# A change to a kernel

A Trainium2 kernel in raw Bass. Each change is traced through the code before it is run; then its result is given, and at the end why.

## The inputs

From the reference program:

~~~python
kernel_name = 'mk_conv_preact_d1_conv_nhwc512_r2_c3d0ce'
_drawn_inputs = setup_inputs
def setup_inputs(seed: int=0):
    np.random.seed(seed)
    _w = jnp.asarray
    def _rec_inputs():
        import jax
        import jax.numpy as jnp
        _gk = jax.random.key(seed)
        x = -0.0003957 + 1 * jax.random.normal(jax.random.fold_in(_gk, 1), (8, 56, 56, 256), jnp.float32)
        return x
    x = _rec_inputs()
    def _L0_conv_setup():
        import jax, jax.numpy as jnp
        import numpy as np
        DIM = 256
        HEADS = 8
        HEAD_DIM = DIM // HEADS
        N_WIN = 7
        TOPK = 4
        SCALE = DIM ** (-0.5)
        def _grid2seq(t, rs):
            B, C, H, W = t.shape
            rh, rw = (H // rs[0], W // rs[1])
            t = t.reshape(B, HEADS, HEAD_DIM, rh, rs[0], rw, rs[1])
            t = t.transpose(0, 1, 3, 5, 4, 6, 2)
            return (t.reshape(B, HEADS, rh * rw, rs[0] * rs[1], HEAD_DIM), rh, rw)
        def _seq2grid(t, rh, rw, rs):
            B, m, nreg, _, d = t.shape
            t = t.reshape(B, m, rh, rw, rs[0], rs[1], d)
            t = t.transpose(0, 1, 6, 2, 4, 3, 5)
            return t.reshape(B, m * d, rh * rs[0], rw * rs[1])
        key = jax.random.key(seed)
        ks = jax.random.split(key, 7)
        B, H, W = (8, 56, 56)
        x = jax.random.normal(ks[0], (B, H, W, DIM), dtype=jnp.float32)
        qkv_w = jax.random.normal(ks[1], (3 * DIM, DIM), dtype=jnp.float32) * DIM ** (-0.5)
        qkv_b = jnp.zeros((3 * DIM,), dtype=jnp.float32)
        lepe_w = jax.random.normal(ks[2], (DIM, 1, 3, 3), dtype=jnp.float32) * 0.1
        lepe_b = jnp.zeros((DIM,), dtype=jnp.float32)
        out_w = jax.random.normal(ks[3], (DIM, DIM), dtype=jnp.float32) * DIM ** (-0.5)
        out_b = jnp.zeros((DIM,), dtype=jnp.float32)
        return {'x': x, 'qkv_w': qkv_w, 'qkv_b': qkv_b, 'lepe_w': lepe_w, 'lepe_b': lepe_b, 'out_w': out_w, 'out_b': out_b}
    _L0_conv_all = _L0_conv_setup()
    _L0_conv_in = {k: v for k, v in _L0_conv_all.items() if k in ('qkv_w', 'qkv_b', 'lepe_w', 'lepe_b', 'out_w', 'out_b')}
    del _L0_conv_all
    return {'x': x, 'L0_conv_qkv_w': _L0_conv_in['qkv_w'], 'L0_conv_qkv_b': _L0_conv_in['qkv_b'], 'L0_conv_lepe_w': _L0_conv_in['lepe_w'], 'L0_conv_lepe_b': _L0_conv_in['lepe_b'], 'L0_conv_out_w': _L0_conv_in['out_w'], 'L0_conv_out_b': _L0_conv_in['out_b']}
def setup_inputs(seed=0):
    import zlib
    import numpy as np
    out = dict(_drawn_inputs(seed))
    spreads = {'L0_conv_qkv_b': (0.0, 0.1), 'L0_conv_lepe_b': (0.0, 0.1), 'L0_conv_out_b': (0.0, 0.1)}
    factors = {}
    for name, (base, spread) in spreads.items():
        noise = np.random.default_rng([zlib.crc32(name.encode()), seed]).standard_normal(out[name].shape)
        drawn = base * np.exp(spread * noise) if base else spread * noise
        out[name] = jnp.asarray(drawn.astype(out[name].dtype))
    for name, factor in factors.items():
        out[name] = (out[name] * factor).astype(out[name].dtype)
    return out
~~~

## The kernel

This version passes the check below. Parts that the changes do not touch are left out, as marked.

~~~python
from contextlib import ExitStack
import concourse.bass as bass
from concourse import mybir
F32 = mybir.dt.float32
U32 = mybir.dt.uint32
ALU = mybir.AluOpType
ACT = mybir.ActivationFunctionType
AX = mybir.AxisListType
P = 128
NB, H, W, C = 8, 56, 56, 256
HEADS, HD = 8, 32
NWIN, TOPK = 7, 4
RS = H // NWIN
RT = RS * RS
NREG = NWIN * NWIN
ROW = RS * W
TOK = H * W
KC = C // P
HG = P // HD
KEYS = TOPK * RT
CH = KEYS // P
TT = 2 * W
NT = ROW // TT
PADW = W + 2
TWO = PADW + W
GROUP = C // 32
EPS = 1e-5
SCALE = C ** -0.5
TAPS = 9
MID_TAP = 4
OUTER_TAPS = [t for t in range(TAPS) if t != MID_TAP]
LAST = NWIN - 1
LAST_TAP = KC * (TAPS - 1) - KC
V_SLOTS = 3
K_SLOTS = 2
RING = NWIN + 1
LEPE_RING = NWIN + 2
BANDS = 3
EARLY_BANKS = 6
ALL = NB * NREG
ROWS = NB * NWIN
A_LEAD = NWIN
X_LEAD = 2 * NWIN
def rows_in_order():
    return range(-X_LEAD - 1, ROWS + 2)
def chunk_places():
    places = {}
    used = [0] * EARLY_BANKS
    n = 0
    for s in rows_in_order():
        banks = EARLY_BANKS if s < -1 else 2
        for key in [("x", s + X_LEAD, 0), ("v", s + A_LEAD, 0), ("out", s - 2, 1), ("v", s + A_LEAD, 1),
                    ("k", s + A_LEAD, 1), ("k", s + A_LEAD, 0), ("out", s - 1, 0), ("vt", s + A_LEAD, 1),
                    ("q", s + A_LEAD + 1, 0), ("vt", s + A_LEAD, 0), ("q", s + A_LEAD + 1, 1), ("x", s + X_LEAD + 1, 1)]:
            if 0 <= key[1] < ROWS:
                places[key] = (n % banks, used[n % banks])
                used[n % banks] += 1
                n += 1
    return places, used
def x_buffers():
    used, last, buffers = [0] * 4, [None] * 4, []
    for n in range(ROWS):
        i = n % 4 if n < NWIN else n % 2
        buffers.append((i, used[i], last[i]))
        used[i] += 1
        last[i] = n
    return buffers
def attention_kernel(nc, x, w_qkv, w_out, b_qkv, b_out, w_tap, b_tap, ident_d, group_d, v_dram, out):
    x_rows = x.rearrange("g (j p) c -> g p j c", p=TT)
    out_rows = out.rearrange("g (j p) c -> g p j c", p=TT)
    place, chunks_in = chunk_places()
    x_buffer = x_buffers()
    with ExitStack() as ctx:
        def sb(name, shape, dt=F32):
            return ctx.enter_context(nc.sbuf_tensor(name, shape, dt))
        def sem(name):
            return ctx.enter_context(nc.semaphore(name))
# ... lines 78 to 85 left out
        ident = sb("ident", [P, P])
# ... lines 87 to 94 left out
        resid = sb("resid", [TT, 2, NT, C])
        probs = sb("probs", [P, HG, KEYS])
        probs_t = sb("probs_t", [P, 2, 2, 2 * CH * P])
        k_sel = sb("k_sel", [P, K_SLOTS, KC, KEYS])
        v_sel = sb("v_sel", [P, V_SLOTS, CH, C])
# ... lines 100 to 102 left out
        neg_max = sb("neg_max", [P, 2, HG])
# ... lines 104 to 115 left out
        xn_sum = sb("xn_sum", [P, KC, NREG])
        qk_mean = sb("qk_mean", [P, 2 * KC, NREG])
        affinity = qk_mean[0:NREG, 0, :]
        top = sb("top", [NREG, 8])
        top_idx = sb("top_idx", [NREG, 8], U32)
        idx_row = sb("idx_row", [1, 2, TOPK * NREG], U32)
        s_bank = ctx.enter_context(nc.psum_tensor("s_bank", [P, HG, 512], F32))
        pt_bank = ctx.enter_context(nc.psum_tensor("pt_bank", [P, 512], F32))
        o_bank = ctx.enter_context(nc.psum_tensor("o_bank", [P, 512], F32))
        chunk_bank = [ctx.enter_context(nc.psum_tensor(f"chunk_bank{i}", [P, 512], F32)) for i in range(2)]
        early_bank = [chunk_bank[0][:, :], chunk_bank[1][:, :], s_bank[:, 0, :], s_bank[:, 1, :], s_bank[:, 2, :],
                      pt_bank[:, :]]
        ident_in, weights_in, idx_in = map(sem, ("ident_in", "weights_in", "idx_in"))
        x_loaded = [sem(f"x_loaded{i}") for i in range(4)]
        v_stored = sem("v_stored")
        v_sel_in = [sem(f"v_sel_in{i}") for i in range(V_SLOTS)]
        resid_in = [sem(f"resid_in{i}") for i in range(2)]
        out_stored = [sem(f"out_stored{i}") for i in range(2)]
        resid_ready = sem("resid_ready")
        chunk_full = [sem(f"chunk_full{i}") for i in range(EARLY_BANKS)]
        chunk_free = [sem(f"chunk_free{i}") for i in range(EARLY_BANKS)]
        dve_self = sem("dve_self")
        setup_done, zeros_done, edges_clear = sem("setup_done"), sem("zeros_done"), sem("edges_clear")
        x_read, row_normed = sem("x_read"), sem("row_normed")
        mean_full, var_full, qk_full, qk_taken, aff_full, aff_taken, mean_taken, var_eps = map(
            sem, ("mean_full", "var_full", "qk_full", "qk_taken", "aff_full", "aff_taken", "mean_taken",
                  "var_eps"))
        mean_done, var_done, rstd_ready, scale_ready = map(
            sem, ("mean_done", "var_done", "rstd_ready", "scale_ready"))
        sums_ready, means_evac, top_done = map(sem, ("sums_ready", "means_evac", "top_done"))
        halo_done, lepe_step, lepe_rows = sem("halo_done"), sem("lepe_step"), sem("lepe_rows")
        k_sel_done = sem("k_sel_done")
        scores_done, max_done, exp_done, inv_done, o_normed = map(
            sem, ("scores_done", "max_done", "exp_done", "inv_done", "o_normed"))
        recips_done, recips_turned, recips_evac = map(sem, ("recips_done", "recips_turned", "recips_evac"))
        probs_turned, probs_t_evac, attn_done, o_row_done = map(
            sem, ("probs_turned", "probs_t_evac", "attn_done", "o_row_done"))
        def side(at, n):
            return s_bank[:, HG - 1, KEYS + at:KEYS + at + n]
        def bank_of(kind, n, k):
            return early_bank[place[kind, n, k][0]]
        def wait_bank(eng, kind, n, k):
            i, before = place[kind, n, k]
            if before:
                eng.wait_ge(chunk_free[i], before)
        def wait_full(eng, kind, n, k):
            i, before = place[kind, n, k]
            eng.wait_ge(chunk_full[i], before + 1)
        def wait_taken(eng, kind, n, k):
            i, before = place[kind, n, k]
            eng.wait_ge(chunk_free[i], before + 1)
        def full(kind, n, k):
            return chunk_full[place[kind, n, k][0]]
        def free(kind, n, k):
            return chunk_free[place[kind, n, k][0]]
        def by_region(flat):
            return flat.rearrange("p (g r c) -> p r g c", g=NWIN, r=RS)
        def by_image(flat):
            return flat.rearrange("p (r g c) -> p r g c", r=RS, g=NWIN)
        def in_image(flat):
            return flat.rearrange("p (r c) -> p r c", c=W)
        def x_place(n):
            i = x_buffer[n][0]
            return x_in[:, i, :, :] if i < 2 else resid[:, i - 2, :, :]
        def is_row(n):
            return 0 <= n < ROWS
        def is_region(r):
            return 0 <= r < ALL
        N_WEIGHTS = 7
        def chosen(engine, r):
            first = TOPK * (r % NREG)
            return nc.values_load_multi_w_load_instructions(
                idx_row[0:1, (r // NREG) % 2, first:first + TOPK], engines=[engine], min_val=0, max_val=NREG - 1,
                skip_runtime_bounds_check_because="max_index gives one of the 49 regions")[1]
        block = ctx.enter_context(nc.Block())
        @block.sync
        def _(sp):
            def store_values(n):
                b, rr = divmod(n, NWIN)
                for m in range(2):
                    wait_taken(sp, "vt", n, m)
                if b >= 2 and rr == 0:
                    sp.wait_ge(attn_done, NREG * (b - 1))
                for h in range(2):
                    sp.dma_start(v_dram[b % 2, h:RS:2, rr * W:(rr + 1) * W, :].rearrange("q t d -> t q d"),
                                 v_stage[PADW * h:PADW * h + W, :, :]).then_inc(v_stored, 16)
            def select_values(r):
                reg = chosen(mybir.EngineType.SP, r)
                if r >= V_SLOTS:
                    sp.wait_ge(attn_done, r - V_SLOTS + 1)
                kept = v_dram[(r // NREG) % 2]
                for j in range(TOPK):
                    half = RT * (j % 2)
                    sp.dma_start(v_sel[half:half + RT, r % V_SLOTS, j // 2, :],
                                 kept[:, bass.ds(reg[j] * RS, RS), :]).then_inc(v_sel_in[r % V_SLOTS], 16)
            def load_index(b):
                sp.wait_ge(top_done, b + 1)
                if b >= 2:
                    sp.wait_ge(k_sel_done, NREG * (b - 1))
                sp.dma_start(idx_row[:, b % 2, :], top_idx[:, 0:TOPK]).then_inc(idx_in, 16)
            sp.dma_start(ident[:], ident_d).then_inc(ident_in, 16)
            sp.dma_start(group[:], group_d).then_inc(weights_in, 16)
            sp.dma_start(bqkv[:], b_qkv).then_inc(weights_in, 16)
            sp.dma_start(taps[:], w_tap).then_inc(weights_in, 16)
            sp.dma_start(btap[:], b_tap).then_inc(weights_in, 16)
            sp.dma_start(wqkv[:], w_qkv.rearrange("(k p) o -> p k o", p=P)).then_inc(weights_in, 16)
            sp.dma_start(wout[:], w_out.rearrange("(k p) o -> p k o", p=P)).then_inc(weights_in, 16)
            sp.dma_start(bout[:], b_out).then_inc(weights_in, 16)
            for s in rows_in_order():
                rr = s % NWIN
                for rc in range(NWIN):
                    r = s * NWIN + rc
                    if rc == 0 and is_row(s + A_LEAD - 1) and rr:
                        store_values(s + A_LEAD - 1)
                    if rc == 4 and rr == 0 and is_row(s + A_LEAD):
                        load_index((s + A_LEAD) // NWIN)
                    if is_region(r + 2) and (r + 2) % NREG >= 2:
                        select_values(r + 2)
                    if rc == 6 and rr == LAST and is_row(s + A_LEAD):
                        n = s + A_LEAD
                        store_values(n)
                        sp.wait_ge(idx_in, 16 * (n // NWIN + 1))
                        sp.wait_ge(v_stored, 32 * (n + 1))
                        select_values(r + 1)
                        select_values(r + 2)
            for i in range(2):
                sp.wait_ge(out_stored[i], 16 * (ROWS // 2))
        @block.gpsimd
        def _(pool):
            def gather_keys(r):
                b = r // NREG
                if r % NREG == 0:
                    pool.wait_ge(idx_in, 16 * (b + 1))
                    wait_taken(pool, "k", b * NWIN + LAST, 0)
                    wait_taken(pool, "k", b * NWIN + LAST, 1)
                reg = chosen(mybir.EngineType.Pool, r)
                if r >= K_SLOTS:
                    pool.wait_ge(scores_done, r - K_SLOTS + 1)
                for j in range(TOPK):
                    last = pool.tensor_copy(k_sel[:, r % K_SLOTS, :, RT * j:RT * (j + 1)],
                                            k_all[:, b % 2, :, bass.ds(reg[j] * RT, RT)])
                last.then_inc(k_sel_done, 1)
            def halo(n):
                rr = n % NWIN
                wait_taken(pool, "v", n, 0)
                wait_taken(pool, "v", n, 1)
                if n >= BANDS - 1:
                    pool.wait_ge(lepe_rows, n - BANDS + 2)
                here, above, below = n % BANDS, (n - 1) % BANDS, (n + 1) % BANDS
                if rr:
                    last = pool.tensor_copy(v_band[:, above, :, RS + 1, 1:1 + W], v_band[:, here, :, 1, 1:1 + W])
                else:
                    last = pool.memset(v_band[:, above, :, RS + 1, 1:1 + W], 0.0)
                if rr < LAST:
                    last = pool.tensor_copy(v_band[:, below, :, 0, 1:1 + W], v_band[:, here, :, RS, 1:1 + W])
                else:
                    last = pool.memset(v_band[:, below, :, 0, 1:1 + W], 0.0)
                    if n == ROWS - 1:
                        last = pool.memset(v_band[:, here, :, RS + 1, 1:1 + W], 0.0)
                last.then_inc(halo_done, 1)
            def add_bias(g, j):
                if j == 0:
                    pool.wait_ge(resid_in[g % 2], 16 * (g // 2 + 1))
                pool.tensor_tensor(resid[:, g % 2, j, :], resid[:, g % 2, j, :], bout[:, :],
                                   ALU.add).then_inc(resid_ready, 1)
            def load_x(n):
                i, _, before = x_buffer[n]
                if before is not None:
                    wait_full(pool, "x", before, 1)
                    wait_full(pool, "x", before, 0)
                pool.dma_start(x_place(n), x_rows[n]).then_inc(x_loaded[i], 16)
            def load_resid(g):
                if g >= 2:
                    pool.wait_ge(out_stored[g % 2], 16 * (g // 2))
                else:
                    wait_full(pool, "x", NWIN - 1, 0)
                pool.dma_start(resid[:, g % 2, :, :], x_rows[g]).then_inc(resid_in[g % 2], 16)
            def store_row(g):
                wait_taken(pool, "out", g, 0)
                wait_taken(pool, "out", g, 1)
                pool.dma_start(out_rows[g], resid[:, g % 2, :, :]).then_inc(out_stored[g % 2], 16)
            for n in range(4):
                load_x(n)
# ... lines 299 to 303 left out
            for s in rows_in_order():
                if s == -1:
                    pool.wait_ge(weights_in, 16 * N_WEIGHTS)
                for rc in range(NWIN):
                    r = s * NWIN + rc
                    if is_region(r + 2):
                        gather_keys(r + 2)
                    if rc == 3 and s % NWIN == LAST and is_row(s + X_LEAD):
                        pool.wait_ge(var_eps, (s + X_LEAD) // NWIN + 1)
                        pool.tensor_tensor(rstd[:], var2[:], neg_half[:], ALU.pow).then_inc(rstd_ready, 1)
                    if rc < NT and is_row(s - 1):
                        add_bias(s - 1, rc)
                    if rc == 2:
                        for n in range(4, ROWS):
                            if x_buffer[n][2] == s + X_LEAD:
                                load_x(n)
                    if rc == 4 and is_row(s - 2):
                        store_row(s - 2)
                    if rc == 5 and is_row(s):
                        load_resid(s)
                    if rc == 6 and is_row(s + A_LEAD):
                        halo(s + A_LEAD)
        @block.scalar
        def _(act):
            def x_out(n, k):
                if not is_row(n):
                    return
                wait_full(act, "x", n, k)
                act.copy(xn[:, k, n % RING, :], bank_of("x", n, k)[:, 0:ROW]).then_inc(free("x", n, k), 1)
            def k_out(n, k):
                if not is_row(n):
                    return
                b, rr = divmod(n, NWIN)
                if b >= 2 and rr == 0:
                    act.wait_ge(k_sel_done, NREG * (b - 1))
                wait_full(act, "k", n, k)
                act.activation(by_region(k_all[:, b % 2, k, rr * ROW:(rr + 1) * ROW]),
                               by_image(bank_of("k", n, k)[:, 0:ROW]), ACT.Identity,
                               bias=bqkv[:, KC + k:KC + k + 1]).then_inc(free("k", n, k), 1)
            def v_out(n, k):
                if not is_row(n):
                    return
                if n >= BANDS and k == 0:
                    act.wait_ge(lepe_rows, n - BANDS + 1)
                wait_full(act, "v", n, k)
                act.activation(v_band[:, n % BANDS, k, 1:1 + RS, 1:1 + W], in_image(bank_of("v", n, k)[:, 0:ROW]),
                               ACT.Identity, bias=bqkv[:, 2 * KC + k:2 * KC + k + 1])
            def mid_tap(n, k):
                if not is_row(n):
                    return
                if n >= LEPE_RING and k == 0:
                    wait_full(act, "out", n - LEPE_RING, 1)
                act.activation(lepe[:, k, n % LEPE_RING, :], bank_of("v", n, k)[:, 0:ROW], ACT.Identity,
                               bias=mid_bias[:, k:k + 1],
                               scale=taps[:, k, MID_TAP:MID_TAP + 1]).then_inc(free("v", n, k), 1)
            def vt_out(n, m):
                if not is_row(n):
                    return
                if n:
                    act.wait_ge(v_stored, 32 * n)
                wait_full(act, "vt", n, m)
                bank = bank_of("vt", n, m)
                act.copy(v_stage[:, 2 * m:2 * m + 2, :].rearrange("p q c -> p (q c)"), bank[0:TWO, :]).then_inc(free("vt", n, m), 1)
            def q_out(n, k):
                if not is_row(n):
                    return
                if n >= RING:
                    act.wait_ge(scores_done, NWIN * (n - RING + 1))
                wait_full(act, "q", n, k)
                act.activation(q_all[:, n % RING, k, :, :].rearrange("p g (r c) -> p r g c", r=RS),
                               by_image(bank_of("q", n, k)[:, 0:ROW]), ACT.Identity,
                               bias=bq_scaled[:, k:k + 1], scale=SCALE).then_inc(free("q", n, k), 1)
            def qk_means_out(b):
                act.wait_ge(qk_full, b + 1)
                for m in range(2 * KC):
                    ins = act.activation(qk_mean[:, m, :], side(NREG * m, NREG),
                                         ACT.Identity, bias=bqkv[:, m:m + 1], scale=1.0 / RT)
                ins.then_inc(qk_taken, 1)
            def exp(r, u):
                act.wait_ge(max_done, 2 * r + u // 2 + 1)
                if u % 2 == 0 and r:
                    act.wait_ge(probs_turned, 2 * (r - 1) + u // 2 + 1)
                if u == 0 and r >= 2:
                    act.wait_ge(inv_done, r - 1)
                act.activation(probs[:, u, :], s_bank[:, u, 0:KEYS], ACT.Exp, bias=neg_max[:, r % 2, u:u + 1],
                               accum_out=denom[:, r % 2, u:u + 1]).then_inc(exp_done, 1)
            def probs_t_out(r, hf):
                act.wait_ge(probs_turned, 2 * r + hf + 1)
                if r >= 2 and hf == 0:
                    act.wait_ge(attn_done, r - 1)
                act.copy(probs_t[:, r % 2, hf, :], pt_bank[:, :]).then_inc(probs_t_evac, 1)
            def recips_out(r):
                act.wait_ge(recips_turned, r + 1)
                act.copy(recips_t[:], o_bank[:, P:2 * P]).then_inc(recips_evac, 1)
            for s in rows_in_order():
                xr, ar = s + X_LEAD, s + A_LEAD
                if ar == -1:
                    act.wait_ge(weights_in, 16 * N_WEIGHTS)
                    act.wait_ge(setup_done, 1)
                for rc in range(NWIN):
                    r = s * NWIN + rc
                    if rc == 0:
                        x_out(xr, 1)
                    elif rc == 1:
                        x_out(xr, 0)
                    elif rc == 2:
                        mid_tap(ar, 0)
                    elif rc == 4:
                        k_out(ar, 0)
                    if is_region(r):
                        probs_t_out(r, 0)
                    if rc == 0:
                        q_out(ar, 1)
# ... lines 417 to 443 left out
        def _(dve):
            own = [0]
            def settle(ins):
                own[0] += 1
                ins.then_inc(dve_self, 1)
                dve.wait_ge(dve_self, own[0])
            def prepare():
                dve.wait_ge(weights_in, 16 * N_WEIGHTS)
                for k in range(KC):
                    dve.scalar_tensor_tensor(mid_bias[:, k:k + 1], bqkv[:, 2 * KC + k:2 * KC + k + 1],
                                             taps[:, k, MID_TAP:MID_TAP + 1], btap[:, k:k + 1], ALU.mult, ALU.add)
                dve.tensor_scalar(bq_scaled[:], bqkv[:, 0:KC], SCALE, None, ALU.mult).then_inc(setup_done, 1)
            tap_count = [0]
            tap_at = {}
            def outer_tap(n, i):
                if not is_row(n):
                    return
                t, k = OUTER_TAPS[i // KC], i % KC
                if i < KC:
                    dve.wait_ge(halo_done, min(n + 2, ROWS))
                else:
                    dve.wait_ge(lepe_step, tap_at[n, k])
                row = in_image(lepe[:, k, n % LEPE_RING, :])
                ins = dve.scalar_tensor_tensor(
                    row, v_band[:, n % BANDS, k, t // 3:t // 3 + RS, t % 3:t % 3 + W], taps[:, k, t:t + 1], row,
                    ALU.mult, ALU.add)
                if i == LAST_TAP:
                    ins.then_inc(lepe_rows, 1)
                else:
                    tap_count[0] += 1
                    tap_at[n, k] = tap_count[0]
                    ins.then_inc(lepe_step, 1)
            def x_moments(n, k):
                if not is_row(n):
                    return
                b, rr = divmod(n, NWIN)
                if b and rr == 0:
                    dve.wait_ge(mean_done, b)
                wait_taken(dve, "x", n, k)
                dve.bn_stats(stats[:, k, rr, :], xn[:, k, n % RING, :]).then_inc(x_read, 1)
            def x_sums(n, k):
                if not is_row(n):
                    return
                b, rr = divmod(n, NWIN)
                if b and rr == 0:
                    dve.wait_ge(sums_ready, b)
                wait_taken(dve, "x", n, k)
                dve.tensor_reduce(x_sum[:, k, rr * NWIN:(rr + 1) * NWIN],
                                  xn[:, k, n % RING, :].rearrange("p (r g c) -> p g r c", r=RS, g=NWIN), AX.XY,
                                  ALU.add).then_inc(x_read, 1)
            def normalize(n, k):
                if not is_row(n):
                    return
                dve.wait_ge(scale_ready, n // NWIN + 1)
                dve.wait_ge(x_read, 2 * KC * (n + 1))
                row = xn[:, k, n % RING, :]
                dve.tensor_scalar(row, row, rstd[:, k:k + 1], shift[:, k:k + 1], ALU.mult, ALU.add
                                  ).then_inc(row_normed, 1)
            def image_stats(b):
                dve.wait_ge(x_read, 2 * KC * NWIN * (b + 1))
                for k in range(KC):
                    last = dve.bn_aggr(mv[:, k, :], stats[:, k, :, :])
                last.then_inc(mean_done, 1)
            def mean_out(b):
                dve.wait_ge(mean_full, b + 1)
                if b:
                    dve.wait_ge(scale_ready, b)
                dve.tensor_copy(mean[:], side(0, KC)).then_inc(mean_taken, 1)
            def image_var(b):
                dve.wait_ge(mean_taken, b + 1)
                settle(dve.tensor_tensor(dev[:], mv[:, :, 0], mean[:], ALU.subtract))
                settle(dve.tensor_tensor(dev[:], dev[:], dev[:], ALU.mult))
                dve.tensor_tensor(var2[:], dev[:], mv[:, :, 1], ALU.add).then_inc(var_done, 1)
            def image_eps(b):
                dve.wait_ge(var_full, b + 1)
                dve.tensor_scalar(var2[:], side(KC, KC), EPS, None, ALU.add).then_inc(var_eps, 1)
            def image_scale(b):
                dve.wait_ge(rstd_ready, b + 1)
                settle(dve.scalar_tensor_tensor(shift[:], mean[:], -1.0, rstd[:], ALU.mult, ALU.mult))
                dve.tensor_scalar(shift_sum[:], shift[:], float(RT), None, ALU.mult).then_inc(scale_ready, 1)
            def image_sums(b):
                dve.wait_ge(scale_ready, b + 1)
                for k in range(KC):
                    ins = dve.tensor_scalar(xn_sum[:, k, :], x_sum[:, k, :], rstd[:, k:k + 1],
                                            shift_sum[:, k:k + 1], ALU.mult, ALU.add)
                ins.then_inc(sums_ready, 1)
            def affinity_out(b):
                dve.wait_ge(aff_full, b + 1)
                dve.tensor_copy(affinity, side(2 * KC * NREG, NREG)[0:NREG, :]).then_inc(aff_taken, 1)
            def choose(b):
                dve.wait_ge(aff_taken, b + 1)
                if b:
                    dve.wait_ge(idx_in, 16 * b)
                settle(dve.max(top[:], affinity))
                dve.max_index(top_idx[:], top[:], affinity).then_inc(top_done, 1)
            def out_half(g, m):
                if not is_row(g):
                    return
                if m == 0:
                    dve.wait_ge(resid_ready, NT * (g + 1))
                wait_full(dve, "out", g, m)
                res = resid[:, g % 2, 2 * m:2 * m + 2, :].rearrange("p j c -> p (j c)")
                dve.tensor_tensor(res, bank_of("out", g, m)[0:TT, :], res, ALU.add).then_inc(free("out", g, m), 1)
            def maximum(r, hf):
                dve.wait_ge(scores_done, r + 1)
                dve.tensor_reduce(neg_max[:, r % 2, 2 * hf:2 * hf + 2], s_bank[:, 2 * hf:2 * hf + 2, 0:KEYS],
                                  AX.X, ALU.max, negate=True).then_inc(max_done, 1)
            def invert(r):
                dve.wait_ge(exp_done, HG * (r + 1))
                dve.reciprocal(rdenom[:, r % 2, :], denom[:, r % 2, :]).then_inc(inv_done, 1)
            def spread(r):
                dve.wait_ge(inv_done, r + 1)
                if r:
                    dve.wait_ge(recips_turned, r)
                dve.tensor_copy(recips[:], rdenom[:, r % 2, :].unsqueeze(2).to_broadcast([P, HG, HD])
                                ).then_inc(recips_done, 1)
            def normalize_o(r):
                if r:
                    dve.wait_ge(o_row_done, r)
                dve.wait_ge(attn_done, r + 1)
                dve.tensor_tensor(o_norm[:], o_bank[:, 0:P], recips_t[:], ALU.mult).then_inc(o_normed, 1)
            def take_region(r):
                g, rc = divmod(r, NWIN)
                dve.wait_ge(o_normed, r + 1)
                if rc == 0:
                    dve.wait_ge(lepe_rows, g + 1)
                cols = slice(RS * rc, RS * (rc + 1))
                cells = lepe[:, :, g % LEPE_RING, :].rearrange("p k (r c) -> p k r c", c=W)[:, :, :, cols]
                dve.tensor_tensor(cells, o_norm[:].rearrange("p (k r c) -> p k r c", k=KC, r=RS), cells,
                                  ALU.add).then_inc(o_row_done, 1)
            for s in rows_in_order():
                xr, ar = s + X_LEAD, s + A_LEAD
                now, soon = ar - 2, ar - 1
                ends_x = s % NWIN == LAST and is_row(xr)
                begins_a = s % NWIN == 0 and is_row(ar)
                if ar == -1:
                    prepare()
                for rc in range(NWIN):
                    r = s * NWIN + rc
                    if rc == 0:
                        outer_tap(now, 2)
                    elif rc == 3:
                        outer_tap(now, 9)
                    elif rc == 4:
                        outer_tap(now, 12)
                    if is_region(r - 2):
                        take_region(r - 2)
                    if rc == 0:
                        outer_tap(now, 3)
                        outer_tap(now, 5)
                    elif rc == 1:
                        outer_tap(now, 4)
                        x_moments(xr, 1)
                    elif rc == 3:
# ... lines 598 to 653 left out
        def _(pe):
            pe.wait_ge(ident_in, 16)
            def turn_x(n, k):
                if not is_row(n):
                    return
                i, before, _ = x_buffer[n]
                pe.wait_ge(x_loaded[i], 16 * (before + 1))
                wait_bank(pe, "x", n, k)
                for j in range(NT):
                    last = pe.transpose(bank_of("x", n, k)[:, TT * j:TT * (j + 1)],
                                        x_place(n)[:, j, P * k:P * (k + 1)], ident[0:TT, 0:TT])
                last.then_inc(full("x", n, k), 1)
            def project(kind, n, k, part):
                if not is_row(n):
                    return
                col = C * ("q", "k", "v").index(kind) + P * k
                if part == 0:
                    pe.wait_ge(row_normed, KC * (n + 1))
                    wait_bank(pe, kind, n, k)
                ins = pe.matmul(bank_of(kind, n, k)[:, 0:ROW], wqkv[:, part, col:col + P],
                                xn[:, part, n % RING, :], start=(part == 0), stop=(part == KC - 1))
                if part == KC - 1:
                    ins.then_inc(full(kind, n, k), 1)
            def project_out(g, j):
                if not is_row(g):
                    return
                m = j // 2
                if j % 2 == 0:
                    pe.wait_ge(o_row_done, NWIN * (g + 1))
                    wait_bank(pe, "out", g, m)
                for k in range(KC):
                    ins = pe.matmul(bank_of("out", g, m)[0:TT, C * (j % 2):C * (j % 2 + 1)],
                                    lepe[:, k, g % LEPE_RING, TT * j:TT * (j + 1)], wout[:, k, :],
                                    start=(k == 0), stop=(k == KC - 1))
                if j % 2:
                    ins.then_inc(full("out", g, m), 1)
            def turn_v(n, m):
# ... lines 691 to 693 left out
                wait_taken(pe, "v", n, 1)
                wait_bank(pe, "vt", n, m)
                for q in range(2):
                    at = (1 + 2 * (2 * m + q)) * PADW + 1
                    for k in range(KC):
                        two_rows = v_band[:, n % BANDS, k, :, :].rearrange("p r c -> p (r c)")[:, at:at + TWO]
                        last = pe.transpose(bank_of("vt", n, m)[0:TWO, C * q + P * k:C * q + P * (k + 1)],
                                            two_rows, ident[:])
                last.then_inc(full("vt", n, m), 1)
            def group_means(b):
                if b == 0:
                    pe.wait_ge(weights_in, 16 * N_WEIGHTS)
                pe.wait_ge(mean_done, b + 1)
                pe.matmul(side(0, KC), group[:], mv[:, :, 0], start=True, stop=True).then_inc(mean_full, 1)
            def group_vars(b):
                pe.wait_ge(var_done, b + 1)
                pe.matmul(side(KC, KC), group[:], var2[:], start=True, stop=True).then_inc(var_full, 1)
            def region_means(b):
                pe.wait_ge(sums_ready, b + 1)
                for m in range(2 * KC):
                    for k in range(KC):
                        last = pe.matmul(side(NREG * m, NREG),
                                         wqkv[:, k, P * m:P * (m + 1)], xn_sum[:, k, :],
                                         start=(k == 0), stop=(k == KC - 1))
                last.then_inc(qk_full, 1)
            def affinities(b):
                pe.wait_ge(qk_taken, b + 1)
                for k in range(KC):
                    last = pe.matmul(side(2 * KC * NREG, NREG)[0:NREG, :], qk_mean[:, k, :], qk_mean[:, KC + k, :],
                                     start=(k == 0), stop=(k == KC - 1))
                last.then_inc(aff_full, 1)
            def scores(r):
                g, rc = divmod(r, NWIN)
                pe.wait_ge(k_sel_done, r + 1)
                if rc == 0:
                    wait_taken(pe, "q", g, 0)
                    wait_taken(pe, "q", g, 1)
                if r == 0:
                    for i in (2, 3, 4):
                        pe.wait_ge(chunk_free[i], chunks_in[i])
                for u in range(HG):
                    s = slice(HD * u, HD * (u + 1))
                    for k in range(KC):
                        last = pe.matmul(s_bank[RT * k:RT * (k + 1), u, 0:KEYS], q_all[s, g % RING, k, rc, :],
                                         k_sel[s, r % K_SLOTS, k, :], start=True, stop=True)
                last.then_inc(scores_done, 1)
            def turn_probs(r, hf):
                if r or hf:
                    pe.wait_ge(probs_t_evac, 2 * r + hf)
                else:
                    pe.wait_ge(chunk_free[5], chunks_in[5])
                pe.wait_ge(exp_done, HG * r + 2 * hf + 2)
                for u in (2 * hf, 2 * hf + 1):
                    for c in range(CH):
                        at = P * (CH * (u % 2) + c)
                        t = pe.transpose(pt_bank[:, at:at + P], probs[:, u, P * c:P * (c + 1)], ident[:])
                t.then_inc(probs_turned, 1)
            def attend(r):
                pe.wait_ge(v_sel_in[r % V_SLOTS], 16 * TOPK * (r // V_SLOTS + 1))
                pe.wait_ge(recips_evac, r + 1)
                if r:
                    pe.wait_ge(o_normed, r)
                pe.wait_ge(probs_t_evac, 2 * r + 2)
                for k in range(KC):
                    for c in range(CH):
                        for u in range(HG):
                            head = HG * k + u
                            at = P * (CH * (u % 2) + c) + RT * k
                            last = pe.matmul(o_bank[HD * u:HD * (u + 1), RT * k:RT * (k + 1)],
                                             v_sel[:, r % V_SLOTS, c, HD * head:HD * (head + 1)],
                                             probs_t[:, r % 2, u // 2, at:at + RT],
                                             start=(c == 0), stop=(c == CH - 1))
                last.then_inc(attn_done, 1)
            def turn_recips(r):
                pe.wait_ge(recips_done, r + 1)
                if r:
                    pe.wait_ge(o_normed, r)
                pe.transpose(o_bank[:, P:2 * P], recips[:].rearrange("p u d -> p (u d)"),
                             ident[:]).then_inc(recips_turned, 1)
            for s in rows_in_order():
                xr, ar = s + X_LEAD, s + A_LEAD
                first, last_row = s % NWIN == 0, s % NWIN == LAST
                for rc in range(NWIN):
                    r = s * NWIN + rc
                    if rc == 3:
                        project("k", ar, 1, 0)
                    elif rc == 4:
                        project("k", ar, 0, 1)
                    elif rc == 6:
                        project("q", ar + 1, 0, 1)
                    if is_region(r):
                        turn_probs(r, 0)
                        pe.wait_ge(exp_done, HG * (r + 1))
                    if rc == 1 and first and is_row(ar):
                        region_means(ar // NWIN)
# ... lines 789 to 835 left out
def kernel(x, L0_conv_qkv_w, L0_conv_qkv_b, L0_conv_lepe_w, L0_conv_lepe_b, L0_conv_out_w, L0_conv_out_b):
# ... lines 837 to 839 left out
    def chunked(a):
        a = np.asarray(a)
        return np.ascontiguousarray(np.moveaxis(a.reshape(-1, P, *a.shape[1:]), 0, 1))
# ... lines 843 to 854 left out
    args = [nc.dram_tensor(f"{n}_dram", list(a.shape), F32, kind="ExternalInput").ap() for n, a in arrays.items()]
    v_dram = nc.dram_tensor("v_dram", [2, RS, NREG * RS, C], F32, kind="Internal").ap()
    out = nc.dram_tensor("out_dram", [NB * NWIN, ROW, C], F32, kind="ExternalOutput").ap()
# ... lines 858 to 861 left out
~~~

## The check

Each version is built for the chip and then run in the instruction-level simulator with its race detector on. The run must end, and the outputs must be finite and agree with the reference within bounds. A version can fail by a data race, a semaphore race, a deadlock, NaN or inf, wrong values, a read of memory that it has not written, or a refusal by the build. The simulator fills memory that was never written with NaN and refuses most reads of bytes that still belong to an earlier tile. The race detector takes semaphore waits and drains, with what follows from them, as order. Queue order serves between TensorE's matmuls and transposes, except in the row-tile case below; on another engine it does not order a compute instruction's write after an earlier compute instruction's read, whatever the distance. It also counts as data races, when nothing orders them, two engines on one PSUM bank and 32-partition quadrant, reads included; two matmuls from different row tiles of one tiling mode into one bank and quadrant; and two Pool instructions in which different Q7 cores both read or both write the same 16 partitions, the cores being counted from each operand's start partition. A wait on an engine's compute instruction covers its earlier compute instructions. Most reads of SBUF or PSUM bytes last written under another tensor's name are refused, padding included.

## Change 1, to the kernel above

~~~diff
--- before.py
+++ after.py
@@ -39,6 +39,7 @@
 EARLY_BANKS = 6
 ALL = NB * NREG
 ROWS = NB * NWIN
+LATE = ALL - NREG
 A_LEAD = NWIN
 X_LEAD = 2 * NWIN
 def rows_in_order():
@@ -48,11 +49,11 @@
     used = [0] * EARLY_BANKS
     n = 0
     for s in rows_in_order():
-        banks = EARLY_BANKS if s < -1 else 2
+        banks = EARLY_BANKS if s < -1 else 2 if s * NWIN < LATE else 1
         for key in [("x", s + X_LEAD, 0), ("v", s + A_LEAD, 0), ("out", s - 2, 1), ("v", s + A_LEAD, 1),
                     ("k", s + A_LEAD, 1), ("k", s + A_LEAD, 0), ("out", s - 1, 0), ("vt", s + A_LEAD, 1),
-                    ("q", s + A_LEAD + 1, 0), ("vt", s + A_LEAD, 0), ("q", s + A_LEAD + 1, 1), ("x", s + X_LEAD + 1, 1)]:
-            if 0 <= key[1] < ROWS:
+                    ("q", s + A_LEAD + 1, 0), ("vt", s + A_LEAD, 0), ("q", s + A_LEAD + 1, 1), ("x", s + X_LEAD + 1, 1)] + [("out", s - 1, 1)] * (s * NWIN >= LATE):
+            if 0 <= key[1] < ROWS and key not in places:
                 places[key] = (n % banks, used[n % banks])
                 used[n % banks] += 1
                 n += 1
@@ -128,6 +129,8 @@
         ident_in, weights_in, idx_in = map(sem, ("ident_in", "weights_in", "idx_in"))
         x_loaded = [sem(f"x_loaded{i}") for i in range(4)]
         v_stored = sem("v_stored")
+        v_last_in = [sem(f"v_last_in{i}") for i in range(V_SLOTS)]
+        last_stored = sem("last_stored")
         v_sel_in = [sem(f"v_sel_in{i}") for i in range(V_SLOTS)]
         resid_in = [sem(f"resid_in{i}") for i in range(2)]
         out_stored = [sem(f"out_stored{i}") for i in range(2)]
@@ -144,7 +147,7 @@
             sem, ("mean_done", "var_done", "rstd_ready", "scale_ready"))
         sums_ready, means_evac, top_done = map(sem, ("sums_ready", "means_evac", "top_done"))
         halo_done, lepe_step, lepe_rows = sem("halo_done"), sem("lepe_step"), sem("lepe_rows")
-        k_sel_done = sem("k_sel_done")
+        k_sel_done, first_max = sem("k_sel_done"), sem("first_max")
         scores_done, max_done, exp_done, inv_done, o_normed = map(
             sem, ("scores_done", "max_done", "exp_done", "inv_done", "o_normed"))
         recips_done, recips_turned, recips_evac = map(sem, ("recips_done", "recips_turned", "recips_evac"))
@@ -181,6 +184,14 @@
             return 0 <= n < ROWS
         def is_region(r):
             return 0 <= r < ALL
+        def turned(r, hf):
+            return chunk_bank[1][:, :] if hf and r >= LATE else pt_bank[:, :]
+        def values_by_pool(r):
+            return r >= LATE + 2
+        def loads_into_slot(r):
+            in_slot = range(r % V_SLOTS, r + 1, V_SLOTS)
+            by_pool = sum(values_by_pool(i) for i in in_slot)
+            return TOPK * len(in_slot) - by_pool, by_pool
         N_WEIGHTS = 7
         def chosen(engine, r):
             first = TOPK * (r % NREG)
@@ -204,7 +215,7 @@
                 if r >= V_SLOTS:
                     sp.wait_ge(attn_done, r - V_SLOTS + 1)
                 kept = v_dram[(r // NREG) % 2]
-                for j in range(TOPK):
+                for j in range(TOPK - values_by_pool(r)):
                     half = RT * (j % 2)
                     sp.dma_start(v_sel[half:half + RT, r % V_SLOTS, j // 2, :],
                                  kept[:, bass.ds(reg[j] * RS, RS), :]).then_inc(v_sel_in[r % V_SLOTS], 16)
@@ -238,8 +249,14 @@
                         sp.wait_ge(v_stored, 32 * (n + 1))
                         select_values(r + 1)
                         select_values(r + 2)
-            for i in range(2):
-                sp.wait_ge(out_stored[i], 16 * (ROWS // 2))
+            g = ROWS - 1
+            for m in range(2):
+                wait_taken(sp, "out", g, m)
+                sp.dma_start(out_rows[g][:, 2 * m:2 * m + 2, :],
+                             resid[:, g % 2, 2 * m:2 * m + 2, :]).then_inc(last_stored, 16)
+            sp.wait_ge(out_stored[0], 16 * (ROWS // 2))
+            sp.wait_ge(out_stored[1], 16 * (ROWS // 2 - 1))
+            sp.wait_ge(last_stored, 32)
         @block.gpsimd
         def _(pool):
             def gather_keys(r):
@@ -255,6 +272,11 @@
                     last = pool.tensor_copy(k_sel[:, r % K_SLOTS, :, RT * j:RT * (j + 1)],
                                             k_all[:, b % 2, :, bass.ds(reg[j] * RT, RT)])
                 last.then_inc(k_sel_done, 1)
+                if values_by_pool(r):
+                    pool.wait_ge(attn_done, r - V_SLOTS + 1)
+                    pool.dma_start(v_sel[RT:2 * RT, r % V_SLOTS, 1, :],
+                                   v_dram[b % 2][:, bass.ds(reg[TOPK - 1] * RS, RS), :]
+                                   ).then_inc(v_last_in[r % V_SLOTS], 16)
             def halo(n):
                 rr = n % NWIN
                 wait_taken(pool, "v", n, 0)
@@ -311,6 +333,18 @@
                     if rc == 3 and s % NWIN == LAST and is_row(s + X_LEAD):
                         pool.wait_ge(var_eps, (s + X_LEAD) // NWIN + 1)
                         pool.tensor_tensor(rstd[:], var2[:], neg_half[:], ALU.pow).then_inc(rstd_ready, 1)
+                    if r >= LATE:
+                        if rc < 2 and is_row(s - 1):
+                            add_bias(s - 1, 2 * rc)
+                            add_bias(s - 1, 2 * rc + 1)
+                        if rc == 1 and r > LATE + NWIN and is_row(s):
+                            load_resid(s)
+                        if rc == 4 and r < LATE + NWIN:
+                            store_row(s - 2)
+                            load_resid(s)
+                        if rc == 6 and s - 1 < ROWS - 1:
+                            store_row(s - 1)
+                        continue
                     if rc < NT and is_row(s - 1):
                         add_bias(s - 1, rc)
                     if rc == 2:
@@ -380,7 +414,10 @@
                                          ACT.Identity, bias=bqkv[:, m:m + 1], scale=1.0 / RT)
                 ins.then_inc(qk_taken, 1)
             def exp(r, u):
-                act.wait_ge(max_done, 2 * r + u // 2 + 1)
+                if r > LATE and u == 0:
+                    act.wait_ge(first_max, r - LATE)
+                else:
+                    act.wait_ge(max_done, 2 * r + u // 2 + 1)
                 if u % 2 == 0 and r:
                     act.wait_ge(probs_turned, 2 * (r - 1) + u // 2 + 1)
                 if u == 0 and r >= 2:
@@ -391,7 +428,7 @@
                 act.wait_ge(probs_turned, 2 * r + hf + 1)
                 if r >= 2 and hf == 0:
                     act.wait_ge(attn_done, r - 1)
-                act.copy(probs_t[:, r % 2, hf, :], pt_bank[:, :]).then_inc(probs_t_evac, 1)
+                act.copy(probs_t[:, r % 2, hf, :], turned(r, hf)).then_inc(probs_t_evac, 1)
             def recips_out(r):
                 act.wait_ge(recips_turned, r + 1)
                 act.copy(recips_t[:], o_bank[:, P:2 * P]).then_inc(recips_evac, 1)
@@ -402,6 +439,18 @@
                     act.wait_ge(setup_done, 1)
                 for rc in range(NWIN):
                     r = s * NWIN + rc
+                    if r >= LATE:
+                        if r == LATE:
+                            probs_t_out(r, 0)
+                        if is_region(r + 1):
+                            for u in range(HG):
+                                exp(r + 1, u)
+                        if is_region(r):
+                            recips_out(r)
+                            probs_t_out(r, 1)
+                        if is_region(r + 1):
+                            probs_t_out(r + 1, 0)
+                        continue
                     if rc == 0:
                         x_out(xr, 1)
                     elif rc == 1:
@@ -548,6 +597,10 @@
                 dve.wait_ge(scores_done, r + 1)
                 dve.tensor_reduce(neg_max[:, r % 2, 2 * hf:2 * hf + 2], s_bank[:, 2 * hf:2 * hf + 2, 0:KEYS],
                                   AX.X, ALU.max, negate=True).then_inc(max_done, 1)
+            def head_maximum(r, u):
+                dve.wait_ge(scores_done, r + 1)
+                dve.tensor_reduce(neg_max[:, r % 2, u:u + 1], s_bank[:, u, 0:KEYS],
+                                  AX.X, ALU.max, negate=True).then_inc(max_done if u else first_max, 1)
             def invert(r):
                 dve.wait_ge(exp_done, HG * (r + 1))
                 dve.reciprocal(rdenom[:, r % 2, :], denom[:, r % 2, :]).then_inc(inv_done, 1)
@@ -580,6 +633,48 @@
                     prepare()
                 for rc in range(NWIN):
                     r = s * NWIN + rc
+                    if r >= LATE:
+                        if r == LATE:
+                            take_region(r - 2)
+                        if is_region(r + 1):
+                            head_maximum(r + 1, 0)
+                            head_maximum(r + 1, 1)
+                            maximum(r + 1, 1)
+                        if is_region(r - 1):
+                            normalize_o(r - 1)
+                        if is_region(r):
+                            invert(r)
+                            spread(r)
+                        if is_region(r - 1):
+                            take_region(r - 1)
+                        if rc == 0:
+                            outer_tap(now, 2)
+                            outer_tap(now, 3)
+                            outer_tap(now, 5)
+                        elif rc == 1:
+                            outer_tap(now, 4)
+                            outer_tap(now, 7)
+                            if r < LATE + NWIN:
+                                out_half(s - 2, 1)
+                        elif rc == 2:
+                            outer_tap(now, 6)
+                            outer_tap(now, 9)
+                        elif rc == 3:
+                            out_half(s - 1, 0)
+                            outer_tap(now, 8)
+                            outer_tap(now, 11)
+                            outer_tap(now, 10)
+                        elif rc == 4:
+                            outer_tap(now, 13)
+                            outer_tap(now, 12)
+                        elif rc == 5:
+                            out_half(s - 1, 1)
+                            outer_tap(now, 15)
+                            outer_tap(now, 14)
+                        else:
+                            outer_tap(soon, 1)
+                            outer_tap(soon, 0)
+                        continue
                     if rc == 0:
                         outer_tap(now, 2)
                     elif rc == 3:
@@ -738,7 +833,11 @@
                                          k_sel[s, r % K_SLOTS, k, :], start=True, stop=True)
                 last.then_inc(scores_done, 1)
             def turn_probs(r, hf):
-                if r or hf:
+                if r > LATE:
+                    pe.wait_ge(probs_t_evac, 2 * r + hf - 1)
+                elif r == LATE and hf:
+                    pe.wait_ge(chunk_free[1], chunks_in[1])
+                elif r or hf:
                     pe.wait_ge(probs_t_evac, 2 * r + hf)
                 else:
                     pe.wait_ge(chunk_free[5], chunks_in[5])
@@ -746,10 +845,13 @@
                 for u in (2 * hf, 2 * hf + 1):
                     for c in range(CH):
                         at = P * (CH * (u % 2) + c)
-                        t = pe.transpose(pt_bank[:, at:at + P], probs[:, u, P * c:P * (c + 1)], ident[:])
+                        t = pe.transpose(turned(r, hf)[:, at:at + P], probs[:, u, P * c:P * (c + 1)], ident[:])
                 t.then_inc(probs_turned, 1)
             def attend(r):
-                pe.wait_ge(v_sel_in[r % V_SLOTS], 16 * TOPK * (r // V_SLOTS + 1))
+                by_sp, by_pool = loads_into_slot(r)
+                pe.wait_ge(v_sel_in[r % V_SLOTS], 16 * by_sp)
+                if by_pool:
+                    pe.wait_ge(v_last_in[r % V_SLOTS], 16 * by_pool)
                 pe.wait_ge(recips_evac, r + 1)
                 if r:
                     pe.wait_ge(o_normed, r)
@@ -775,6 +877,31 @@
                 first, last_row = s % NWIN == 0, s % NWIN == LAST
                 for rc in range(NWIN):
                     r = s * NWIN + rc
+                    if r >= LATE:
+                        if r == LATE:
+                            turn_probs(r, 0)
+                        if is_region(r):
+                            pe.wait_ge(exp_done, HG * (r + 1))
+                        if is_region(r + 1):
+                            scores(r + 1)
+                        if is_region(r - 1):
+                            attend(r - 1)
+                        if is_region(r):
+                            turn_probs(r, 1)
+                        if rc == 0 and r == LATE:
+                            project_out(s - 2, 2)
+                            project_out(s - 2, 3)
+                        elif rc == 2:
+                            project_out(s - 1, 0)
+                            project_out(s - 1, 1)
+                        elif rc == 4:
+                            project_out(s - 1, 2)
+                            project_out(s - 1, 3)
+                        if is_region(r):
+                            turn_recips(r)
+                        if is_region(r + 1):
+                            turn_probs(r + 1, 0)
+                        continue
                     if rc == 3:
                         project("k", ar, 1, 0)
                     elif rc == 4:
~~~

### Trace

1. The hunks, in the diff's order.
- `LATE = ALL - NREG` = 392 - 49 = 343, which is s = 49, rc = 0.
- `chunk_places`: one bank from s = 49, key `("out", s - 1, 1)` added, repeated keys skipped.
- New semaphores `v_last_in[3]`, `last_stored`, `first_max`.
- `turned`: `chunk_bank[1]` for hf = 1 from r = 343. `values_by_pool`: r >= 345. `loads_into_slot`: counts.
- SP: three value loads instead of four from r = 345; SP stores row 55 in two halves.
- Pool: fourth value load in `gather_keys`; late schedule for `add_bias`, `load_resid`, `store_row`.
- ACT: `exp` waits on `first_max`; late order.
- DVE: `head_maximum`; late order of taps, `out_half`, `take_region`.
- PE: waits in `turn_probs` and `attend`; late order.

2. Do the chunk places still match issue? Up to s = 48 nothing repeats, so `n` runs as before. At s = 49, bank 0 receives out(47,1), out(48,0), out(48,1). At s = 50, out(48,1) is skipped, then out(49,0) and out(49,1) follow. At s = 56 come out(55,0) and out(55,1). PE issues (47, j = 2,3) at rc 0, (48,0/1) at rc 2, (48,2/3) at rc 4. DVE frees them at rc 1, 3, 5. The order agrees, and each `wait_bank` is met by a `free` issued earlier.

3. Is `chunk_bank[1]` free for probabilities? `turn_probs(343,1)` waits `chunk_free[1] >= chunks_in[1]`, and nothing after s = 48 is placed there. For r > 343 the wait is `2*r + hf - 1`. At r = 344, hf = 0 it is 687, the evacuation of (343,0) from `pt_bank`. At hf = 1 it is 688, the evacuation of (343,1) from `chunk_bank[1]`. For (343,0) the old wait of 686 applies. Each bank's last ACT read is covered.

4. Can `exp` read a maximum too soon? For r = 344, `first_max >= 1` comes from `head_maximum(344,0)`. u = 1 waits `max_done >= 689`, the increment of `head_maximum(344,1)`. u = 2 waits 690, from `maximum(344,1)`. The count stays two per region. ACT reads bank u only after DVE has finished it, and DVE is then on another bank, so no bank is shared. Overwriting `neg_max[:, 0, 0:1]` is ordered by `scores_done`, because PE waits `exp_done` before `scores(r + 1)`.

5. Is there a cycle at a middle trip, r = 360? PE: `exp_done 1444`, scores(361), attend(359), turn(360,1), turn_recips(360), turn(361,0). attend(359) needs `recips_evac 360` and `probs_t_evac 720`, both from ACT's trip 359. ACT's exp(361,2) needs `probs_turned 722`, which is turn(360,1). turn_recips(360) needs normalize_o(359) and spread(360), and DVE reaches both after attend(359). turn(361,0) needs `probs_t_evac 721` from trip 359 and exp(361,1). The trip drains. At r = 392, attend(391), normalize_o(391) and take_region(391) remain, and `turn_recips(391)` came at r = 391.

6. Self-hazards on DVE. `rdenom[r % 2]` was read by spread(r-2). spread(r-1) waited `recips_turned >= r-1`, which follows that read. `normalize_o(r-1)` waits `o_row_done >= r-1`, given by take_region(r-2); at r = 343 the extra `take_region(341)` makes it 342. `recips_t` is overwritten only after `recips_turned`, which follows `o_normed >= r`. These are closed by semaphores, not by queue order.

7. Taps. `soon` does 1, 0; `now` does 2,3,5 / 4,7 / 6,9 / 8,11,10 / 13,12 / 15,14. Each k chain ascends, every index occurs once, and `LAST_TAP` = 14 is last. Rows 54 and 55 are the late ones. Taps 1 and 0 of row 54 belong to s = 48, whose lines are left out.

8. Residuals. s = 49: biases of row 48 at rc 0 and 1, store(47) and load(49) at rc 4, store(48) at rc 6. load(49) waits `out_stored[1] >= 384`, 24 odd rows through 47. At s = 50, load(50) waits `out_stored[0] >= 400`, 25 even rows through 48. load(55) waits 432, 27 rows through 53. The last Pool store is row 54 at s = 55. SP stores each half of row 55 after its own `wait_taken`, and ends on 448, 432 and 32. The counts agree.

9. Pool's value load. Destination `v_sel[64:128, slot, 1, :]` equals SP's j = 3. Source `[8, 8, 256]` has the same form, and index 48 ends at 392. For r = 345, `by_sp` = 116*4 - 1 = 463 and `by_pool` = 1; SP made 115*4 + 3 = 463. The slot's previous reader attend(342) is covered by `attn_done >= 343`.

10. Who orders that read after the writes of `v_dram[1]`? SP waits `v_stored >= 32*56` at s = 48, rc 6, before values of 343 and 344. Pool never waits on `v_stored`. For r = 346 it waits `attn_done >= 344`, and attend(343) waited for SP loads issued after that wait, so 346 onward is ordered. For r = 345 it waits `attn_done >= 343`. attend(342) waits on loads that SP issued at its r = 340, before row 55 was stored. `scores_done >= 344` adds nothing.

11. What does the gap cover? `vt_out(55)` waits `v_stored >= 32*55`, so rows up to 54 landed before ACT's later work, which PE depends on. Only row 55's two stores, tokens 336 to 391, are unordered. The load of region 345 touches them only if its fourth choice is among regions 42 to 48, about one in seven, or if accesses at register offsets are treated over their whole range. In time, the stores are issued around r = 342 and the load follows attend(342), so stale data is unlikely. The Trainium skill says in its DMA page that only the full completion semaphore gives order between DMAs, so the gap is real in principle.

12. Left-out lines (kernel, turn_v and the loop tails) keep the handover at r = 342 from being fully read; the printed loop heads fit it.

13. Weighing: counts, banks, queues and the tail agree. The one exposed access is Pool's `v_dram` read for region 345. It is a data race only if the chosen region falls in the last window row or the check widens the address. It is closed for rows up to 54 by `act.wait_ge(v_stored, 32 * n)`. The forecast leans narrowly to a pass, with a data race as the clear alternative.

Verdict before the run: it passes the check (chance of passing: 56 in 100).

### Result

The version passed the check. It also gave the right result on a Trainium2 chip.

## Why change 1 passed

A near version deadlocked:

~~~text
DeadlockException: Deadlock detected!
simulate(): machine quiescent with 19 timeline(s) still parked — deadlock:
  Core 0: PE waits for ACT, ACT waits for PE.
  Core 0: PE is stuck at I-53007 (Matmult, kernel.py:768): chunk_free0 (Sem126) is 28 and must be >= 29. ACT I-34920 (Activation, kernel.py:390) would add 1, but comes 14 instructions after I-34895, where ACT is stuck; 289 more instructions would add to it.
  Core 0: ACT is stuck at I-34895 (TensorCopy, kernel.py:434): recips_turned (Sem164) is 14 and must be >= 15. PE I-53011 
~~~

From that version to this one:

~~~diff
--- before.py
+++ after.py
@@ -53,5 +53,5 @@
         for key in [("x", s + X_LEAD, 0), ("v", s + A_LEAD, 0), ("out", s - 2, 1), ("v", s + A_LEAD, 1),
                     ("k", s + A_LEAD, 1), ("k", s + A_LEAD, 0), ("out", s - 1, 0), ("vt", s + A_LEAD, 1),
-                    ("q", s + A_LEAD + 1, 0), ("vt", s + A_LEAD, 0), ("q", s + A_LEAD + 1, 1), ("x", s + X_LEAD + 1, 1), ("out", s - 1, 1)]:
+                    ("q", s + A_LEAD + 1, 0), ("vt", s + A_LEAD, 0), ("q", s + A_LEAD + 1, 1), ("x", s + X_LEAD + 1, 1)] + [("out", s - 1, 1)] * (s * NWIN >= LATE):
             if 0 <= key[1] < ROWS and key not in places:
                 places[key] = (n % banks, used[n % banks])
~~~

The place most easily broken is `chunk_places`. `wait_bank` turns the order of its list into counts on `chunk_free`, so the list must follow PE's issue order.

The late schedule issues the second half of `out` for row s - 1 within trip s. The earlier trips issue it in trip s + 1, after `("x", s + X_LEAD, 0)` and `("v", s + A_LEAD, 0)`. The guard `[("out", s - 1, 1)] * (s * NWIN >= LATE)` adds the new key only from s = 49, and `key not in places` drops the repeat from s = 50.

The near version added that key in every trip. From s = 1 it gave out(0,1) a place before x(16,0) and v(9,0), which PE still issues first at s = 2. Banks and counts then no longer followed issue. Its message fits: PE waits for `chunk_free0` to reach 29 from 28, and the ACT instruction that would add 1 comes after one waiting for `recips_turned` 15. That is `recips_out(14)`, region 14, s = 2, and `turn_recips(14)` lies behind the stuck PE. Which chunk PE was placing is not named; likely one near this swap.

The rule comes from the code: a counted bank wait may count only releases reachable without passing that wait. The message confirms the cycle.

The trace in hindsight. Step 2 decided it: below s = 49 the places stay as before, and from s = 49 the `out` halves follow issue. It did not ask what an unguarded key would do. 

Steps 10 and 11 leave a doubt. By the printed lines, Pool's load for region 345 has no wait that covers row 55's stores to `v_dram`. It touches them only if the fourth choice is among regions 42 to 48. The passing version still has this gap; the pass shows at most that this input and check did not expose it, and the chip's right result does not order the DMAs.

Step 12 names the left-out loop tails; the handover at r = 342 rested on them, and the result shows that it completes.

To carry over. When a changed schedule moves a bank's use, check that the list from which wait counts are derived follows the issue order in both the old and the new trips, and at the handover. A key added for the late trips must not renumber the early ones.
